# A change to a kernel

A Trainium2 kernel in raw Bass. Each change is traced through the code before it is run; then its result is given, and at the end why.

## The inputs

The reference program's inputs, by name, type and shape:

~~~text
x: float32 [32, 32, 256]
itok_B_0_7: int32 [32]
fside_8xS_0: float32 [8, 32]
itok_B_0_3: int32 [32]
itok_B_1_198: int32 [32]
L0_cond_weights: float32 [8, 32, 32]
L1_cond_weights: float32 [8, 32, 32]
L2_cond_W_base: float32 [256, 256]
L2_cond_Wt: float32 [256, 256]
L2_cond_A: float32 [4, 16, 256]
L2_cond_B_w: float32 [4, 256, 16]
L2_cond_Wp: float32 [256, 256]
L2_cond_scaling: float32 [4]
L3_cond_weights: float32 [200, 32, 32]
~~~

## The kernel

This version passes the check below.

~~~python
import concourse.bass as bass
from concourse import mybir
from contextlib import ExitStack
B, C, T = 32, 32, 256
SUBJECTS, CONDITIONS = 8, 200
EXPERTS, RANK = 4, 16
P = 128
J = P // C
G = B // J
KC = T // P
ER = EXPERTS * RANK
R4 = P // B
C8 = C // R4
SROWS = SUBJECTS * R4
QW = C + R4
SW = 2 * C8 * C + C
HALF = G // 2
CW = 2 + J + C + P + KC * 2 * ER
SPAD = 2 * SROWS
WARM = (7, 0, 2, 0)
def cond_resid(nc, idx_col, idx_row, subj, const, wtp, x, wb, w3, out):
    fp32, fp32r, bf16, i32 = mybir.dt.float32, mybir.dt.float32r, mybir.dt.bfloat16, mybir.dt.int32
    ALU = mybir.AluOpType
    with ExitStack() as ctx:
        def sb(name, shape, dt=fp32):
            return ctx.enter_context(nc.sbuf_tensor(name, shape, dt))
        def sem(name):
            return ctx.enter_context(nc.semaphore(name))
        cond_col = sb("cond_col", [P, 2], i32)
        cond_rows = sb("cond_rows", [P, 1], i32)
        rows_sb = sb("rows_sb", [P, 2 * B], i32)
        subj_sb = sb("subj_sb", [P, SW + P + 1])
        const_sb = sb("const_sb", [P, CW])
        wtp_sb = sb("wtp_sb", [P, 2, KC, T])
        x_sb = sb("x_sb", [P, G, T])
        m_sb = sb("m_sb", [P, KC, T])
        table = subj_sb[:, 0:SW]
        onehot = subj_sb[:, SW:SW + P]
        subject_of = subj_sb[:, SW + P:SW + P + 1]
        expert_of, scale_of = const_sb[:, 0:1], const_sb[:, 1:2]
        quad = const_sb[:, 2:2 + J]
        eye_c = const_sb[:, CW - KC * 2 * ER - P - C:CW - KC * 2 * ER - P]
        eye_p = const_sb[:, CW - KC * 2 * ER - P:CW - KC * 2 * ER]
        ab_sb = const_sb[:, CW - KC * 2 * ER:CW].rearrange("p (c w n) -> p c w n", c=KC, w=2)
        w3_rows = sb("w3_rows", [P, C8 * C])
        l3raw = sb("l3raw", [P, G, C])
        l3 = sb("l3", [P, G, C])
        l10 = sb("l10", [P, G, SW // C * R4])
        qt = sb("qt", [P, G, QW])
        bd = sb("bd", [P, G, P])
        ql3 = sb("ql3", [P, G, C])
        ql3_hi = sb("ql3_hi", [P, G, C], fp32r)
        ql3_lo = sb("ql3_lo", [P, G, C], fp32r)
        quad_r = sb("quad_r", [P, J], fp32r)
        cb = sb("cb", [P, G, P])
        x2t = sb("x2t", [P, G, KC, P])
        x2t_hi = sb("x2t_hi", [P, G, KC, P], fp32r)
        x2t_lo = sb("x2t_lo", [P, G, KC, P], fp32r)
        m_hi = sb("m_hi", [P, KC, T], fp32r)
        m_lo = sb("m_lo", [P, KC, T], fp32r)
        gt = sb("gt", [P, KC, ER])
        h = sb("h", [P, T])
        h_hi = sb("h_hi", [P, T], fp32r)
        h_lo = sb("h_lo", [P, T], fp32r)
        mask = sb("mask", [P, B // 2])
        z = sb("z", [ER, 2, HALF * P])
        z_parts = sb("z_parts", [P, 2, HALF * P], fp32r)
        y = sb("y", [P, G, T])
        warm = sb("warm", [P, P], bf16)
        bank = [ctx.enter_context(nc.psum_tensor(f"bank{i}", [P, 512], fp32)) for i in range(8)]
        sel_ps = [bank[0][:, 0:C8 * C], bank[1][:, 0:SW - C8 * C]]
        qt_ps = [bank[n][:, 320:320 + HALF * QW].rearrange("p (g c) -> p g c", g=HALF) for n in (1, 2)]
        p_ps = [bank[i][:, 0:2 * C].rearrange("p (g d) -> p g d", g=2) for i in (3, 0, 1, 2)]
        a_ps = [bank[i] for i in (6, 7, 0, 3)]
        c_ps = [bank[i][:, :].rearrange("p (j g d) -> p j g d", j=J // 2, g=G) for i in (5, 1)]
        gt_ps = bank[4][:, 0:KC * ER].rearrange("p (k n) -> p k n", k=KC)
        h_ps = bank[5][:, 0:T]
        z_ps = bank[1]
        y_ps = [bank[i] for i in (2, 6, 7, 4, 5, 0, 3)]
        warm_ps = bank[7]
        cond_loaded, rows_loaded, subj_loaded, const_loaded = map(sem, ("cond_l", "rows_l", "subj_l", "const_l"))
        wp_loaded, wt_loaded, wb_loaded, w3_loaded, w3_asked = map(sem, ("wp_l", "wt_l", "wb_l", "w3_l", "w3_asked"))
        x_loaded = [sem(f"x_l{i}") for i in range(2)]
        stored = sem("stored")
        warm_set, subj_padded, quad_r_done = map(sem, ("warm_set", "subj_padded", "quad_r_done"))
        bd_cleared, cond_rows_done = sem("bd_cleared"), sem("cond_rows_done")
        onehot_done, sel_done, l10_done = sem("onehot_done"), sem("sel_done"), sem("l10_done")
        qt_mm, qt_done, l3raw_done, l3_done = sem("qt_mm"), sem("qt_done"), sem("l3raw_done"), sem("l3_done")
        p_mm, bd_act, bd_dve = sem("p_mm"), sem("bd_act"), sem("bd_dve")
        ql3_done, ql3_hi_done, ql3_lo_done = sem("ql3_done"), sem("ql3_hi_done"), sem("ql3_lo_done")
        c_mm, c_done = sem("c_mm"), sem("c_done")
        gt_mm, h_mm, gt_done, h_done, mask_done = map(sem, ("gt_mm", "h_mm", "gt_done", "h_done", "mask_done"))
        m_done, m_hi_done, m_lo_done = sem("m_done"), sem("m_hi_done"), sem("m_lo_done")
        a_mm, x2t_done, x2t_hi_done, x2t_lo_done = map(sem, ("a_mm", "x2t_done", "x2t_hi_done", "x2t_lo_done"))
        h_hi_done, h_lo_done = sem("h_hi_done"), sem("h_lo_done")
        z_mm, z_done, z_hi_done, z_lo_done = map(sem, ("z_mm", "z_done", "z_hi_done", "z_lo_done"))
        y_mm, y_act, y_dve = sem("y_mm"), sem("y_act"), sem("y_dve")
        block = ctx.enter_context(nc.Block())
        @block.sync
        def _(sp):
            sp.dma_start(subj_sb[0:SPAD, :], subj).then_inc(subj_loaded, 16)
            sp.dma_start(cond_col[:, :], idx_col).then_inc(cond_loaded, 16)
            sp.dma_start(wtp_sb[:, 1], wtp[:, 1]).then_inc(wp_loaded, 16)
            sp.dma_start(wtp_sb[:, 0], wtp[:, 0]).then_inc(wt_loaded, 16)
            sp.dma_start(x_sb[:, 0:2], x[:, 0:2]).then_inc(x_loaded[0], 16)
            sp.wait_ge(w3_asked, 1)
            sp.dma_start(x_sb[:, 2:G], x[:, 2:G]).then_inc(x_loaded[1], 16)
            sp.dma_start(m_sb[:, :, :], wb).then_inc(wb_loaded, 16)
            for n in range(G // 2 - 1):
                sp.wait_ge(y_dve, n + 1)
                sp.wait_ge(y_act, n + 1)
                sp.dma_start(out[:, 2 * n:2 * n + 2], y[:, 2 * n:2 * n + 2]).then_inc(stored, 16)
            sp.wait_ge(y_dve, G // 2)
            sp.dma_start(out[:, G - 2], y[:, G - 2]).then_inc(stored, 16)
            sp.wait_ge(y_act, G // 2)
            sp.dma_start(out[:, G - 1], y[:, G - 1]).then_inc(stored, 16)
            sp.wait_ge(stored, 16 * (G // 2 + 1))
        @block.gpsimd
        def _(pool):
            pool.wait_ge(cond_loaded, 16)
            nc.gpsimd.tensor_scalar(cond_rows[:, :], cond_col[:, 0:1], float(R4), cond_col[:, 1:2],
                                    ALU.mult, ALU.add).then_inc(cond_rows_done, 1)
            pool.wait_ge(cond_rows_done, 1)
            pool.indirect_dma_start(w3_rows[:, :], None, w3,
                                    bass.IndirectOffsetOnAxis(ap=cond_rows[:, :], axis=0),
                                    engine_sem=w3_asked).then_inc(w3_loaded, 16)
            pool.wait_ge(h_done, 1)
            pool.wait_ge(h_hi_done, 1)
            nc.gpsimd.tensor_tensor(h_lo[:, :], h[:, :], h_hi[:, :].bitcast(fp32), ALU.subtract).then_inc(h_lo_done, 1)
            pool.wait_ge(wb_loaded, 16)
            pool.wait_ge(const_loaded, 16)
            for k in range(KC):
                diag = m_sb[:, k, k * P:(k + 1) * P]
                nc.gpsimd.tensor_tensor(diag, diag, eye_p, ALU.add).then_inc(m_done, 1)
            pool.wait_ge(m_hi_done, 1)
            nc.gpsimd.tensor_tensor(m_lo[:, :, :], m_sb[:, :, :], m_hi[:, :, :].bitcast(fp32),
                                    ALU.subtract).then_inc(m_lo_done, 1)
        @block.scalar
        def _(act):
            act.dma_start(rows_sb[:, :], idx_row.partition_broadcast(P)).then_inc(rows_loaded, 16)
            act.dma_start(const_sb[:, :], const).then_inc(const_loaded, 16)
            act.wait_ge(const_loaded, 16)
            nc.scalar.copy(quad_r[:, :], quad).then_inc(quad_r_done, 1)
            for n in range(2):
                act.wait_ge(qt_mm, n + 1)
                nc.scalar.copy(qt[:, HALF * n:HALF * (n + 1), :], qt_ps[n]).then_inc(qt_done, 1)
            act.wait_ge(h_mm, 2 * KC)
            nc.scalar.copy(h[:, :], h_ps).then_inc(h_done, 1)
            nc.scalar.copy(h_hi[:, :], h_ps).then_inc(h_hi_done, 1)
            act.wait_ge(ql3_done, 1)
            nc.scalar.copy(ql3_hi[:, :, :], ql3[:, :, :]).then_inc(ql3_hi_done, 1)
            act.wait_ge(bd_cleared, 1)
            for n in range(G // 2):
                act.wait_ge(p_mm, n + 1)
                for j in range(J // 2, J):
                    q = slice(C * j, C * j + C)
                    last = nc.scalar.copy(bd[q, 2 * n:2 * n + 2, q], p_ps[n][q])
                last.then_inc(bd_act, 1)
            act.wait_ge(m_done, KC)
            nc.scalar.copy(m_hi[:, :, :], m_sb[:, :, :]).then_inc(m_hi_done, 1)
            for n in range(2):
                tiles = slice(HALF * n, HALF * (n + 1))
                for i in range(2):
                    act.wait_ge(c_mm, J // 2 * (i + 1))
                    last = nc.scalar.copy(
                        cb[:, tiles, C * J // 2 * i:C * J // 2 * (i + 1)].rearrange("p g (j d) -> p g j d", j=J // 2),
                        c_ps[i][:, :, tiles].rearrange("p j g d -> p g j d"))
                last.then_inc(c_done, 1)
            def high_part(n):
                pair = slice(2 * n, 2 * n + 2)
                act.wait_ge(x2t_done, n + 1)
                nc.scalar.copy(x2t_hi[:, pair], x2t[:, pair]).then_inc(x2t_hi_done, 1)
            high_part(0)
            high_part(1)
            high_part(2)
            act.wait_ge(gt_mm, KC * KC)
            nc.scalar.copy(gt[:, :, :], gt_ps).then_inc(gt_done, 1)
            high_part(3)
            for n in range(2):
                act.wait_ge(z_done, n + 1)
                nc.scalar.copy(z_parts[0:ER, n], z[:, n]).then_inc(z_hi_done, 1)
            for g in range(1, G, 2):
                act.wait_ge(y_mm, g + 1)
                nc.scalar.copy(y[:, g, :], y_ps[g % len(y_ps)][:, 0:T]).then_inc(y_act, 1)
        @block.vector
        def _(dve):
            nc.vector.memset(warm[:, :], 0.0).then_inc(warm_set, 1)
            nc.vector.memset(subj_sb[SPAD:P, :], 0.0).then_inc(subj_padded, 1)
            nc.vector.memset(bd[:, :, :], 0.0).then_inc(bd_cleared, 1)
            dve.wait_ge(rows_loaded, 16)
            dve.wait_ge(subj_loaded, 16)
            pattern = onehot[0:SROWS, :].rearrange("p (b r) -> p b r", r=R4)
            nc.vector.scalar_tensor_tensor(
                out=pattern, in0=rows_sb[0:SROWS, 0:B].unsqueeze(2).broadcast_to([SROWS, B, R4]),
                scalar=subject_of[0:SROWS, :], in1=pattern, op0=ALU.is_equal, op1=ALU.mult).then_inc(onehot_done, 1)
            dve.wait_ge(const_loaded, 16)
            for n in range(2):
                q = slice(ER * n, ER * n + ER)
                nc.vector.tensor_scalar(mask[q, :], rows_sb[q, B + B // 2 * n:B + B // 2 * (n + 1)],
                                        expert_of[q, :], scale_of[q, :],
                                        ALU.is_equal, ALU.mult).then_inc(mask_done, 1)
            blocks = l10[:, :, :].rearrange("p g (a b) -> p a g b", b=R4)
            for n, part in enumerate((slice(0, C8), slice(C8, SW // C))):
                dve.wait_ge(sel_done, n + 1)
                nc.vector.transpose(blocks[:, part],
                                    sel_ps[n].rearrange("p (a g b) -> p a g b", g=G, b=R4)).then_inc(l10_done, 1)
            dve.wait_ge(w3_loaded, 16)
            nc.vector.transpose(l3raw[:, :, :].rearrange("p g (a b) -> p a g b", b=R4),
                                w3_rows[:, :].rearrange("p (a g b) -> p a g b", g=G, b=R4)).then_inc(l3raw_done, 1)
            dve.wait_ge(l3raw_done, 1)
            nc.vector.tensor_tensor(l3[:, :, :], l3raw[:, :, :], eye_c.unsqueeze(1).broadcast_to([P, G, C]),
                                    ALU.add).then_inc(l3_done, 1)
            dve.wait_ge(l3_done, 1)
            dve.wait_ge(qt_done, 2)
            nc.vector.tensor_tensor(ql3[:, :, :], l3[:, :, :], qt[:, :, C:C + 1].broadcast_to([P, G, C]),
                                    ALU.mult).then_inc(ql3_done, 1)
            dve.wait_ge(bd_cleared, 1)
            for n in range(G // 2):
                dve.wait_ge(p_mm, n + 1)
                for j in range(J // 2):
                    q = slice(C * j, C * j + C)
                    last = nc.vector.tensor_copy(bd[q, 2 * n:2 * n + 2, q], p_ps[n][q])
                last.then_inc(bd_dve, 1)
                if n == 1:
                    dve.wait_ge(ql3_hi_done, 1)
                    nc.vector.tensor_tensor(ql3_lo[:, :, :], ql3[:, :, :], ql3_hi[:, :, :].bitcast(fp32),
                                            ALU.subtract).then_inc(ql3_lo_done, 1)
            def add_bias(n):
                dve.wait_ge(a_mm, n + 1)
                dve.wait_ge(c_done, n // 2 + 1)
                pair = slice(2 * n, 2 * n + 2)
                bias = cb[:, pair].unsqueeze(2).broadcast_to([P, 2, KC, P])
                nc.vector.tensor_tensor(x2t[:, pair], a_ps[n][:, :].rearrange("p (g k n) -> p g k n", g=2, k=KC),
                                        bias, ALU.add).then_inc(x2t_done, 1)
            def low_part(n):
                dve.wait_ge(x2t_hi_done, n + 1)
                pair = slice(2 * n, 2 * n + 2)
                nc.vector.tensor_tensor(x2t_lo[:, pair], x2t[:, pair], x2t_hi[:, pair].bitcast(fp32),
                                        ALU.subtract).then_inc(x2t_lo_done, 1)
            add_bias(0)
            add_bias(1)
            low_part(0)
            add_bias(2)
            add_bias(3)
            low_part(1)
            low_part(2)
            low_part(3)
            dve.wait_ge(z_mm, 1)
            dve.wait_ge(mask_done, 2)
            for n in range(2):
                q = slice(ER * n, ER * n + ER)
                nc.vector.tensor_tensor(z[:, n].rearrange("p (b d) -> p b d", d=C),
                                        z_ps[q, :].rearrange("p (b d) -> p b d", d=C),
                                        mask[q, :].unsqueeze(2).broadcast_to([ER, B // 2, C]),
                                        ALU.mult).then_inc(z_done, 1)
            for n in range(2):
                dve.wait_ge(z_hi_done, n + 1)
                nc.vector.tensor_tensor(z_parts[ER:P, n], z[:, n], z_parts[0:ER, n].bitcast(fp32),
                                        ALU.subtract).then_inc(z_lo_done, 1)
            for g in range(0, G, 2):
                dve.wait_ge(y_mm, g + 1)
                nc.vector.tensor_copy(y[:, g, :], y_ps[g % len(y_ps)][:, 0:T]).then_inc(y_dve, 1)
        @block.tensor
        def _(pe):
            mm = nc.tensor.matmul
            def keep_warm(n):
                for _ in range(n):
                    mm(warm_ps[:, :], warm[:, :], warm[:, 0:1].broadcast_to([P, 512]), start=True, stop=True)
            pe.wait_ge(warm_set, 1)
            keep_warm(WARM[0])
            pe.wait_ge(subj_padded, 1)
            pe.wait_ge(onehot_done, 1)
            mm(sel_ps[0], onehot, table[:, 0:C8 * C], start=True, stop=True).then_inc(sel_done, 1)
            mm(sel_ps[1], onehot, table[:, C8 * C:SW], start=True, stop=True).then_inc(sel_done, 1)
            keep_warm(WARM[1])
            pe.wait_ge(const_loaded, 16)
            pe.wait_ge(wp_loaded, 16)
            def adapters_out(c):
                for n in range(2):
                    mm(h_ps[ER * n:ER * n + ER, :], ab_sb[:, c, 1, :], wtp_sb[:, 1, c, :], start=(c == 0),
                       stop=(c == KC - 1), tile_position=(0, ER * n)).then_inc(h_mm, 1)
            adapters_out(0)
            pe.wait_ge(l10_done, 2)
            for g in range(G):
                for j in range(J):
                    q = slice(C * j, C * j + C)
                    last = mm(qt_ps[g // HALF][q, g % HALF, :], l10[q, g, 0:C], l10[q, g, C:C + QW],
                              start=True, stop=True, tile_position=(C * j, C * j))
                if g % HALF == HALF - 1:
                    last.then_inc(qt_mm, 1)
            def adapters_in(k):
                for c in range(KC):
                    mm(gt_ps[:, k, :], wtp_sb[:, 0, c, k * P:(k + 1) * P], ab_sb[:, c, 0, :],
                       start=(c == 0), stop=(c == KC - 1)).then_inc(gt_mm, 1)
            adapters_out(1)
            keep_warm(WARM[2])
            pe.wait_ge(wt_loaded, 16)
            adapters_in(0)
            pe.wait_ge(l3_done, 1)
            for g in range(G):
                if g % HALF == 0:
                    pe.wait_ge(qt_done, g // HALF + 1)
                for j in range(J):
                    q = slice(C * j, C * j + C)
                    last = mm(p_ps[g // 2][q, g % 2, :], qt[q, g, 0:C], l3[q, g, :], start=True, stop=True,
                              tile_position=(C * j, C * j))
                if g % 2 == 1:
                    last.then_inc(p_mm, 1)
            def left_factors(n):
                if n < 2:
                    pe.wait_ge(x_loaded[n], 16)
                pe.wait_ge(bd_act, n + 1)
                pe.wait_ge(bd_dve, n + 1)
                for g in range(2 * n, 2 * n + 2):
                    for k in range(KC):
                        at = ((g % 2) * KC + k) * P
                        last = mm(a_ps[n][:, at:at + P], x_sb[:, g, k * P:(k + 1) * P], bd[:, g, :],
                                  start=True, stop=True)
                last.then_inc(a_mm, 1)
            keep_warm(WARM[3])
            left_factors(0)
            pe.wait_ge(h_hi_done, 1)
            pe.wait_ge(bd_act, 3)
            pe.wait_ge(bd_dve, 3)
            pe.wait_ge(quad_r_done, 1)
            pe.wait_ge(ql3_hi_done, 1)
            pe.wait_ge(ql3_lo_done, 1)
            for j in range(J):
                one = quad_r[:, j:j + 1].broadcast_to([P, P])
                acc = c_ps[j // 2][:, j % 2]
                mm(acc, one, ql3_hi[:, :, :], start=True, stop=False)
                mm(acc, one, ql3_lo[:, :, :], start=False, stop=True).then_inc(c_mm, 1)
            left_factors(1)
            left_factors(2)
            left_factors(3)
            adapters_in(1)
            pe.wait_ge(m_lo_done, 1)
            def through_base(g):
                if g % 2 == 0:
                    pe.wait_ge(x2t_lo_done, g // 2 + 1)
                if g >= len(y_ps):
                    before = g - len(y_ps)
                    pe.wait_ge(y_act if before % 2 else y_dve, before // 2 + 1)
                for k in range(KC):
                    acc = y_ps[g % len(y_ps)][:, 0:T]
                    mm(acc, x2t_hi[:, g, k, :], m_hi[:, k, :], start=(k == 0), stop=False)
                    mm(acc, x2t_hi[:, g, k, :], m_lo[:, k, :], start=False, stop=False)
                    mm(acc, x2t_lo[:, g, k, :], m_hi[:, k, :], start=False, stop=False)
            def through_adapter(g):
                n, at = g // HALF, g % HALF * P
                if g % HALF == 0:
                    pe.wait_ge(z_hi_done, n + 1)
                    pe.wait_ge(z_lo_done, n + 1)
                acc = y_ps[g % len(y_ps)][:, 0:T]
                mm(acc, z_parts[:, n, at:at + P], h_lo[:, :], start=False, stop=False)
                mm(acc, z_parts[:, n, at:at + P], h_hi[:, :], start=False, stop=True).then_inc(y_mm, 1)
            def adapter_products():
                pe.wait_ge(c_done, 2)
                pe.wait_ge(gt_done, 1)
                pe.wait_ge(x2t_done, G // 2)
                for k in range(KC):
                    for n in range(2):
                        last = mm(z_ps[ER * n:ER * n + ER, :], gt[:, k, :], x2t[:, HALF * n:HALF * (n + 1), k, :],
                                  start=(k == 0), stop=(k == KC - 1), tile_position=(0, ER * n))
                last.then_inc(z_mm, 1)
            for g in range(2):
                through_base(g)
            adapter_products()
            for g in range(2, 6):
                through_base(g)
            pe.wait_ge(h_lo_done, 1)
            for g in range(6):
                through_adapter(g)
            for g in range(6, G):
                through_base(g)
                through_adapter(g)
def kernel(**inputs):
    import numpy as _np
    import concourse.bacc as _bacc
    from concourse import mybir as _mybir
    from concourse.bass_utils import run_bass_kernel_spmd as _run
    a = {k: _np.asarray(v) for k, v in inputs.items()}
    f32 = a["x"].dtype
    w0 = a["L0_cond_weights"].reshape(SUBJECTS, C8, R4, C).transpose(0, 2, 1, 3).reshape(SROWS, C8 * C)
    w1 = a["L1_cond_weights"].reshape(SUBJECTS, C, C8, R4).transpose(0, 3, 2, 1).reshape(SROWS, C8 * C)
    bias = _np.repeat(a["fside_8xS_0"], R4, axis=0)
    eye = _np.eye(C, dtype=f32).reshape(C8, R4, C).transpose(1, 0, 2).reshape(R4, C8 * C)
    table = _np.concatenate([_np.concatenate([w1, w0, bias], 1),
                             _np.concatenate([eye, eye, _np.zeros((R4, C), f32)], 1)], 0)
    table = _np.concatenate([table, _np.zeros((SPAD - len(table), SW), f32)], 0)
    pattern = _np.tile(_np.eye(R4, dtype=f32), (SPAD // R4, B))
    pattern[SROWS + R4:] = 0
    part = _np.arange(P)
    scale = _np.tile(_np.repeat(a["L2_cond_scaling"], RANK), P // ER)[:, None]
    subject = (part[:SPAD] // R4)[:, None].astype(f32)
    const = _np.concatenate([(part % ER // RANK)[:, None].astype(f32), scale,
                             _np.repeat(_np.eye(J, dtype=f32), C, axis=0),
                             _np.tile(_np.eye(C, dtype=f32), (J, 1)), _np.eye(P, dtype=f32)], 1)
    def by_partition(m):
        return m.reshape(KC, P, -1).transpose(1, 0, 2)
    ab = _np.stack([by_partition(a["L2_cond_A"].reshape(ER, T).T),
                    by_partition(a["L2_cond_B_w"].transpose(1, 0, 2).reshape(T, ER))], 2)
    def jg(idx):
        return idx.reshape(G, J).T.reshape(B)
    cond = jg(a["itok_B_1_198"])
    arrays = {
        "idx_col": _np.stack([_np.repeat(cond, R4), (part % R4).astype(cond.dtype)], 1),
        "idx_row": _np.concatenate([jg(a["itok_B_0_7"]), a["itok_B_0_3"]]),
        "subj": _np.concatenate([table, pattern, subject], 1),
        "const": _np.concatenate([const, ab.reshape(P, -1)], 1),
        "wtp": _np.stack([by_partition(a["L2_cond_Wt"]), by_partition(a["L2_cond_Wp"].T)], 1),
        "x": a["x"].reshape(G, J, C, T).transpose(1, 2, 0, 3).reshape(P, G, T),
        "wb": by_partition(a["L2_cond_W_base"].T),
        "w3": a["L3_cond_weights"].transpose(0, 2, 1).reshape(CONDITIONS, C8, R4, C)
              .transpose(0, 2, 1, 3).reshape(CONDITIONS * R4, C8 * C),
    }
    arrays = {f"in_{k}": _np.ascontiguousarray(v) for k, v in arrays.items()}
    nc = _bacc.Bacc("TRN2", target_bir_lowering=False, num_devices=1)
    args = [nc.dram_tensor(k, v.shape, _mybir.dt.from_np(v.dtype), kind="ExternalInput").ap()
            for k, v in arrays.items()]
    out = nc.dram_tensor("out_y", (P, G, T), _mybir.dt.from_np(f32), kind="ExternalOutput").ap()
    cond_resid(nc, *args, out)
    r = _run(nc, [arrays], core_ids=[0])
    y = r.results[0]["out_y"]
    return y.reshape(J, C, G, T).transpose(2, 0, 1, 3).reshape(B, C, T)
~~~

## The check

Each version is built for the chip and then run in the instruction-level simulator with its race detector on. The run must end, and the outputs must be finite and agree with the reference within bounds. A version can fail by a data race, a semaphore race, a deadlock, NaN or inf, wrong values, a read of memory that it has not written, or a refusal by the build. The simulator fills memory that was never written with NaN and refuses most reads of bytes that still belong to an earlier tile.

## Change 1, to the kernel above

~~~diff
--- before.py
+++ after.py
@@ -15,8 +15,9 @@
 QW = C + R4
 SW = 2 * C8 * C + C
 HALF = G // 2
-CW = 2 + J + C + P + KC * 2 * ER
+CW = 2 + J // 2 + C + P + KC * 2 * ER
 SPAD = 2 * SROWS
+AHEAD = 5
 WARM = (7, 0, 2, 0)
 def cond_resid(nc, idx_col, idx_row, subj, const, wtp, x, wb, w3, out):
     fp32, fp32r, bf16, i32 = mybir.dt.float32, mybir.dt.float32r, mybir.dt.bfloat16, mybir.dt.int32
@@ -38,7 +39,7 @@
         onehot = subj_sb[:, SW:SW + P]
         subject_of = subj_sb[:, SW + P:SW + P + 1]
         expert_of, scale_of = const_sb[:, 0:1], const_sb[:, 1:2]
-        quad = const_sb[:, 2:2 + J]
+        quad = const_sb[:, 2:2 + J // 2]
         eye_c = const_sb[:, CW - KC * 2 * ER - P - C:CW - KC * 2 * ER - P]
         eye_p = const_sb[:, CW - KC * 2 * ER - P:CW - KC * 2 * ER]
         ab_sb = const_sb[:, CW - KC * 2 * ER:CW].rearrange("p (c w n) -> p c w n", c=KC, w=2)
@@ -49,9 +50,8 @@
         qt = sb("qt", [P, G, QW])
         bd = sb("bd", [P, G, P])
         ql3 = sb("ql3", [P, G, C])
-        ql3_hi = sb("ql3_hi", [P, G, C], fp32r)
-        ql3_lo = sb("ql3_lo", [P, G, C], fp32r)
-        quad_r = sb("quad_r", [P, J], fp32r)
+        ql3_parts = sb("ql3_parts", [P, 2, G, C], fp32r)
+        quad_r = sb("quad_r", [P, J // 2], fp32r)
         cb = sb("cb", [P, G, P])
         x2t = sb("x2t", [P, G, KC, P])
         x2t_hi = sb("x2t_hi", [P, G, KC, P], fp32r)
@@ -124,9 +124,6 @@
             pool.indirect_dma_start(w3_rows[:, :], None, w3,
                                     bass.IndirectOffsetOnAxis(ap=cond_rows[:, :], axis=0),
                                     engine_sem=w3_asked).then_inc(w3_loaded, 16)
-            pool.wait_ge(h_done, 1)
-            pool.wait_ge(h_hi_done, 1)
-            nc.gpsimd.tensor_tensor(h_lo[:, :], h[:, :], h_hi[:, :].bitcast(fp32), ALU.subtract).then_inc(h_lo_done, 1)
             pool.wait_ge(wb_loaded, 16)
             pool.wait_ge(const_loaded, 16)
             for k in range(KC):
@@ -135,6 +132,9 @@
             pool.wait_ge(m_hi_done, 1)
             nc.gpsimd.tensor_tensor(m_lo[:, :, :], m_sb[:, :, :], m_hi[:, :, :].bitcast(fp32),
                                     ALU.subtract).then_inc(m_lo_done, 1)
+            pool.wait_ge(h_done, 1)
+            pool.wait_ge(h_hi_done, 1)
+            nc.gpsimd.tensor_tensor(h_lo[:, :], h[:, :], h_hi[:, :].bitcast(fp32), ALU.subtract).then_inc(h_lo_done, 1)
         @block.scalar
         def _(act):
             act.dma_start(rows_sb[:, :], idx_row.partition_broadcast(P)).then_inc(rows_loaded, 16)
@@ -146,9 +146,10 @@
                 nc.scalar.copy(qt[:, HALF * n:HALF * (n + 1), :], qt_ps[n]).then_inc(qt_done, 1)
             act.wait_ge(h_mm, 2 * KC)
             nc.scalar.copy(h[:, :], h_ps).then_inc(h_done, 1)
-            nc.scalar.copy(h_hi[:, :], h_ps).then_inc(h_hi_done, 1)
             act.wait_ge(ql3_done, 1)
-            nc.scalar.copy(ql3_hi[:, :, :], ql3[:, :, :]).then_inc(ql3_hi_done, 1)
+            for n in range(2):
+                q = slice(P // 2 * n, P // 2 * (n + 1))
+                nc.scalar.copy(ql3_parts[q, n], ql3[q]).then_inc(ql3_hi_done, 1)
             act.wait_ge(bd_cleared, 1)
             for n in range(G // 2):
                 act.wait_ge(p_mm, n + 1)
@@ -156,8 +157,7 @@
                     q = slice(C * j, C * j + C)
                     last = nc.scalar.copy(bd[q, 2 * n:2 * n + 2, q], p_ps[n][q])
                 last.then_inc(bd_act, 1)
-            act.wait_ge(m_done, KC)
-            nc.scalar.copy(m_hi[:, :, :], m_sb[:, :, :]).then_inc(m_hi_done, 1)
+            nc.scalar.copy(h_hi[:, :], h_ps).then_inc(h_hi_done, 1)
             for n in range(2):
                 tiles = slice(HALF * n, HALF * (n + 1))
                 for i in range(2):
@@ -170,6 +170,8 @@
                 pair = slice(2 * n, 2 * n + 2)
                 act.wait_ge(x2t_done, n + 1)
                 nc.scalar.copy(x2t_hi[:, pair], x2t[:, pair]).then_inc(x2t_hi_done, 1)
+            act.wait_ge(m_done, KC)
+            nc.scalar.copy(m_hi[:, :, :], m_sb[:, :, :]).then_inc(m_hi_done, 1)
             high_part(0)
             high_part(1)
             high_part(2)
@@ -214,6 +216,12 @@
             dve.wait_ge(qt_done, 2)
             nc.vector.tensor_tensor(ql3[:, :, :], l3[:, :, :], qt[:, :, C:C + 1].broadcast_to([P, G, C]),
                                     ALU.mult).then_inc(ql3_done, 1)
+            def bias_low_part(n):
+                q, other = slice(P // 2 * n, P // 2 * (n + 1)), slice(P // 2 * (1 - n), P // 2 * (2 - n))
+                dve.wait_ge(ql3_hi_done, n + 1)
+                nc.vector.tensor_tensor(ql3_parts[other, n], ql3[q], ql3_parts[q, n].bitcast(fp32),
+                                        ALU.subtract).then_inc(ql3_lo_done, 1)
+            bias_low_part(0)
             dve.wait_ge(bd_cleared, 1)
             for n in range(G // 2):
                 dve.wait_ge(p_mm, n + 1)
@@ -222,9 +230,7 @@
                     last = nc.vector.tensor_copy(bd[q, 2 * n:2 * n + 2, q], p_ps[n][q])
                 last.then_inc(bd_dve, 1)
                 if n == 1:
-                    dve.wait_ge(ql3_hi_done, 1)
-                    nc.vector.tensor_tensor(ql3_lo[:, :, :], ql3[:, :, :], ql3_hi[:, :, :].bitcast(fp32),
-                                            ALU.subtract).then_inc(ql3_lo_done, 1)
+                    bias_low_part(1)
             def add_bias(n):
                 dve.wait_ge(a_mm, n + 1)
                 dve.wait_ge(c_done, n // 2 + 1)
@@ -323,13 +329,11 @@
             pe.wait_ge(bd_act, 3)
             pe.wait_ge(bd_dve, 3)
             pe.wait_ge(quad_r_done, 1)
-            pe.wait_ge(ql3_hi_done, 1)
-            pe.wait_ge(ql3_lo_done, 1)
             for j in range(J):
-                one = quad_r[:, j:j + 1].broadcast_to([P, P])
-                acc = c_ps[j // 2][:, j % 2]
-                mm(acc, one, ql3_hi[:, :, :], start=True, stop=False)
-                mm(acc, one, ql3_lo[:, :, :], start=False, stop=True).then_inc(c_mm, 1)
+                pe.wait_ge(ql3_hi_done, j // 2 + 1)
+                pe.wait_ge(ql3_lo_done, j // 2 + 1)
+                mm(c_ps[j // 2][:, j % 2], quad_r[:, j % 2:j % 2 + 1].broadcast_to([P, P]), ql3_parts[:, j // 2],
+                   start=True, stop=True).then_inc(c_mm, 1)
             left_factors(1)
             left_factors(2)
             left_factors(3)
@@ -363,16 +367,18 @@
                         last = mm(z_ps[ER * n:ER * n + ER, :], gt[:, k, :], x2t[:, HALF * n:HALF * (n + 1), k, :],
                                   start=(k == 0), stop=(k == KC - 1), tile_position=(0, ER * n))
                 last.then_inc(z_mm, 1)
-            for g in range(2):
-                through_base(g)
+            through_base(0)
+            through_base(1)
             adapter_products()
-            for g in range(2, 6):
+            for g in range(2, AHEAD):
                 through_base(g)
             pe.wait_ge(h_lo_done, 1)
-            for g in range(6):
+            for g in range(HALF):
                 through_adapter(g)
-            for g in range(6, G):
+            for g in range(AHEAD, G):
                 through_base(g)
+                through_adapter(g - AHEAD + HALF)
+            for g in range(G - AHEAD + HALF, G):
                 through_adapter(g)
 def kernel(**inputs):
     import numpy as _np
@@ -394,7 +400,7 @@
     scale = _np.tile(_np.repeat(a["L2_cond_scaling"], RANK), P // ER)[:, None]
     subject = (part[:SPAD] // R4)[:, None].astype(f32)
     const = _np.concatenate([(part % ER // RANK)[:, None].astype(f32), scale,
-                             _np.repeat(_np.eye(J, dtype=f32), C, axis=0),
+                             _np.tile(_np.repeat(_np.eye(J // 2, dtype=f32), C, axis=0), (2, 1)),
                              _np.tile(_np.eye(C, dtype=f32), (J, 1)), _np.eye(P, dtype=f32)], 1)
     def by_partition(m):
         return m.reshape(KC, P, -1).transpose(1, 0, 2)
~~~

### Trace

1. The diff, in order.
- `CW` and `quad` narrow from `J` = 4 selector columns to `J // 2` = 2. `AHEAD = 5` is new.
- `ql3_hi` and `ql3_lo` become `ql3_parts` [128, 2, 8, 32] fp32r, and `quad_r` becomes [128, 2].
- GpSimd: `h_lo` moves behind `m_lo`.
- ScalarE: the `h_hi` copy moves behind the `bd` copies, `ql3_hi` is split in two halves, and `m_hi` moves behind the `cb` copies.
- VectorE: `bias_low_part(0)` comes before the `bd` loop, and `bias_low_part(1)` at its n == 1.
- TensorE: four single matmuls fill `c_ps` (banks 5 and 1) in place of four pairs, and the y loops are regrouped.
- Host: the selector is `tile(repeat(eye(2), 32), (2, 1))`.

2. Does the const layout still agree? The host columns are 1 + 1 + 2 + 32 + 128 + 256 = 420. `CW` = 2 + 2 + 32 + 128 + 2·2·64 = 420. `eye_c` starts at 420 − 256 − 128 − 32 = 4, straight after `quad` at 2:4. `eye_p` starts at 36 and `ab_sb` at 164. The ab array has KC·2·ER = 256 columns. All views match.

3. Who writes each byte of `ql3_parts`? ScalarE n=0 writes partitions 0:64 of part 0, and n=1 writes partitions 64:128 of part 1. VectorE `bias_low_part(0)` writes `ql3_parts[other, n]`, partitions 64:128 of part 0, and call 1 writes 0:64 of part 1. All 128 partitions of both parts are filled. ScalarE's 64:128 of part 1 and VectorE's 64:128 of part 0 share partitions but lie 1024 bytes apart, each 256 fp32 long, so they are disjoint.

4. Are the VectorE operands legal? In call 1 both inputs, `ql3[q]` and `ql3_parts[q, n]`, start at partition 64. In call 0 both start at 0. The Trainium skill's VectorE page describes a hang hazard for two SBUF inputs in different start quadrants, and here they coincide. Shapes are [64, 8, 32] on all three operands. The output starts 64 partitions away, at 64 or 0. This is the same form as `z_parts[ER:P, n]` written from inputs at 0, and the lanes are remapped by a whole number of quadrants. The mirrored move, 64 to 0, uses legal start quadrants too.

5. Does the arithmetic survive? Selector column 0 is one on partitions 0–31 and 64–95, and column 1 on 32–63 and 96–127.
- j=0, part 0: the high part of rows 0–31 plus partitions 64–95, which hold the low part of rows 0–31. This is the bias of j=0, for every g.
- j=1: high 32–63 plus the low part at 96–127. Correct.
- j=2, part 1: partitions 64–95 hold high rows 64–95, and 0–31 hold low rows 64–95. Correct.
- j=3: high 96–127 and low at 32–63. Correct.

One matmul sums both parts, so `start=True, stop=True` loses nothing. In bank 5, j=1's start clears written-bits that j=0 left, but no later matmul accumulates onto j=0's result. N is 8·32 = 256, half a bank.

6. Are the new counts met? `ql3_hi_done` gets +1, +1 from ScalarE, and `ql3_lo_done` +1, +1 from VectorE. TensorE waits for `j // 2 + 1`: 1 for j=0 and 1, 2 for j=2 and 3. VectorE waits `n + 1`. Each semaphore has a single incrementing queue, which the Trainium skill's PSUM page calls strict FIFO for ScalarE and VectorE, so 1 can only mean the first half. VectorE's read of its own `ql3` follows `ql3_hi_done`, which ScalarE raises only after `act.wait_ge(ql3_done, 1)`. That covers the same-engine read after write. `c_mm` still totals 4, and ScalarE waits 2 then 4.

7. Can TensorE overwrite `h_ps` in bank 5 before the moved `h_hi` copy reads it? The kept line `pe.wait_ge(h_hi_done, 1)` stands before the c loop, and j=0 is the first write into bank 5 after h. The earlier `h` copy from the same bank is in front of it in ScalarE's FIFO. `left_factors(0)`, which may overlap the copy, writes bank 6. For bank 1, `p_ps[2]` is released by `bd_act` ≥ 3 and `bd_dve` ≥ 3, both kept. ScalarE reads bank 5 at `c_mm` ≥ 2 while TensorE writes bank 1, so there is no collision. Closed.

8. Does the moved work form a cycle? ScalarE's `bd` loop needs `p_mm` 1..4, all issued by TensorE before `left_factors(0)`. `h_hi` then releases the c loop. VectorE's call 1 needs `ql3_hi_done` 2, raised before ScalarE's `bd` loop. ScalarE's `cb` copies need `c_mm` 4, then `m_hi` waits `m_done` 2. GpSimd raises those after `wb_loaded` and `const_loaded`, with no h wait in front any more. GpSimd then waits `m_hi_done`, computes `m_lo`, and waits `h_hi_done`, which is already raised. TensorE's `m_lo_done` wait comes after all `left_factors` and `adapters_in(1)`, so ScalarE's and VectorE's inputs exist. `gt_mm` 4 comes from `adapters_in(1)`, before that wait. `w3_asked` is raised by GpSimd's gather ahead of everything moved. No cycle closes.

9. The y schedule: base 0, 1, products, base 2, 3, 4, adapters 0..3. Then g=5: base 5, adapter 4; g=6: base 6, adapter 5; g=7: base 7, adapter 6. The last loop is `range(8 - 5 + 4, 8)` = {7}: adapter 7. Every g gets base before adapter, once. `y_mm` rises in g order, so ScalarE's and VectorE's `g + 1` waits still name the right tile. Adapter 4 meets g % 4 == 0 and waits for 2 on `z_hi_done` and `z_lo_done`.

10. Bank reuse under the new order. Base 2 is bank 7 after `x2t_lo_done` 2, so `a_ps[1]` is read. Base 3 is bank 4 after `gt_done` in `adapter_products`. Base 4 is bank 5 after `c_done` 2. Base 5 is bank 0, where `a_ps[2]` was read before `x2t_lo_done` 3, waited at g=4. Base 6 is bank 3 after `x2t_lo_done` 4. Base 7 returns to bank 2 and waits `y_dve` ≥ 1. Adapter 0 was issued earlier and leads to that copy, so it neither races nor hangs. Open groups 6 and 7 are in banks 3 and 2, so no start clears another's bits. `z_ps` in bank 1 follows `c_done` 2.

11. Late inputs: all adapters come after `pe.wait_ge(h_lo_done, 1)`. `h_lo` reads `h` and `h_hi` after both waits. `m_hi` is covered for TensorE by `m_lo_done`, which follows `m_hi_done`. `x2t_hi` is covered by `x2t_lo_done`.

12. No fault was found. The riskiest access is the delayed `h_hi` read of bank 5 against the first c matmul, closed by `pe.wait_ge(h_hi_done, 1)`. Next is the half-swapped `ql3_parts`, closed by the per-half waits and the periodic selector. The forecast is a pass.

Verdict before the run: it passes the check (chance of passing: 93 in 100).

### Result

The version passed the check.

## Why change 1 passed

A near version failed with a data race:

~~~text
RaceCondition: Serialization hazard (Pool instruction with Q7 core 0 reading SBUF partitions 64-79 then Pool instruction with Q7 core 4 reading SBUF partitions 64-79): the earlier instruction is Pool instruction #9 and engine Pool is only synchronized with Pool instructions through #7 when the current instruction issues; two Q7 cores both reading, or both writing, the same 16 SBUF partitions at the same time can corrupt data and hang the Pool engine (seen on trn2 hardware). Make the Pool engine wait for the earlier instruction's completion before it issues the current one.
Earlier instruction:
[cut]
~~~

From that version to this one:

~~~diff
--- before.py
+++ after.py
@@ -125,9 +125,4 @@
                                     bass.IndirectOffsetOnAxis(ap=cond_rows[:, :], axis=0),
                                     engine_sem=w3_asked).then_inc(w3_loaded, 16)
-            for n in range(2):
-                q, other = slice(P // 2 * n, P // 2 * (n + 1)), slice(P // 2 * (1 - n), P // 2 * (2 - n))
-                pool.wait_ge(ql3_hi_done, n + 1)
-                nc.gpsimd.tensor_tensor(ql3_parts[other, n], ql3[q], ql3_parts[q, n].bitcast(fp32),
-                                        ALU.subtract).then_inc(ql3_lo_done, 1)
             pool.wait_ge(wb_loaded, 16)
             pool.wait_ge(const_loaded, 16)
@@ -222,4 +217,10 @@
             nc.vector.tensor_tensor(ql3[:, :, :], l3[:, :, :], qt[:, :, C:C + 1].broadcast_to([P, G, C]),
                                     ALU.mult).then_inc(ql3_done, 1)
+            def bias_low_part(n):
+                q, other = slice(P // 2 * n, P // 2 * (n + 1)), slice(P // 2 * (1 - n), P // 2 * (2 - n))
+                dve.wait_ge(ql3_hi_done, n + 1)
+                nc.vector.tensor_tensor(ql3_parts[other, n], ql3[q], ql3_parts[q, n].bitcast(fp32),
+                                        ALU.subtract).then_inc(ql3_lo_done, 1)
+            bias_low_part(0)
             dve.wait_ge(bd_cleared, 1)
             for n in range(G // 2):
@@ -229,4 +230,6 @@
                     last = nc.vector.tensor_copy(bd[q, 2 * n:2 * n + 2, q], p_ps[n][q])
                 last.then_inc(bd_dve, 1)
+                if n == 1:
+                    bias_low_part(1)
             def add_bias(n):
                 dve.wait_ge(a_mm, n + 1)
~~~

The easiest place to break was the low part of the bias. Its two halves start at partitions 0 and 64, and each result lands in the opposite half of `ql3_parts`. This version issues both with `nc.vector.tensor_tensor(ql3_parts[other, n], ...)`. VectorE waits `ql3_hi_done` at `n + 1` and raises `ql3_lo_done`. Each call's two inputs share a start partition, and TensorE waits for each half before its matmuls.

The near version put the same subtractions on GpSimd. There the n=1 call reads `ql3[q]` from partition 64, so Q7 core 0 reads partitions 64-79. The next Pool compute, the `diag` add on `m_sb`, starts at partition 0, so core 4 reads 64-79. Nothing between them waits for the subtraction: `wb_loaded` and `const_loaded` are raised by DMAs. The message names cores 0 and 4 and partitions 64-79. Only the n=1 call makes core 0 read those partitions, so it is the earlier instruction. The `diag` add is the first Pool compute after it that makes core 4 read them; the message's own details of the pair are cut.

The deciding rule comes from the message: the Pool engine must wait for an earlier instruction's completion before it issues one in which a different core reads the same 16 partitions that were read, or writes those that were written. In this version every Pool tensor instruction, the moved `h_lo` subtraction included, has operands starting at partition 0, so core k keeps the same partitions throughout. This version has no run on a chip (not run).

The trace in hindsight. The forecast was right. Steps 3 to 6 decided it: the halves fill `ql3_parts`, both VectorE inputs share a start, the two-column selector pairs the correct rows, and the counts reach 2. Steps 7 and 10 correctly close the bank reuse. One gap: step 8 follows GpSimd's order only for a cycle, and no step compares start partitions of neighbouring Pool instructions after `h_lo` moved. They all start at 0, so nothing fails. The result settles in the simulator the doubts over moving 64 partitions across on VectorE, and over the delayed `h_hi` read of bank 5.

To carry over. When a half-partition operation is placed on GpSimd or moved off it, compare the start partition of each operand with those of the neighbouring Pool instructions. Where different Q7 cores would read, or would write, the same 16 partitions, look for a wait on the earlier instruction's completion.
